# A change to a kernel

A Trainium2 kernel in Tile for eight cores. Each change is traced through the code before it is run; then its result is given, and at the end why.

## The inputs

From the reference program:

~~~python
kernel_name = 'mk_decoder_postln_d1_seqx_r4_c0ace6'
~~~

The reference program's inputs, by name, type and shape, before any split over the cores:

~~~text
x: bfloat16 [4, 512, 256]
ctx_512: bfloat16 [4, 1024, 128]
L0_attn_Wq: bfloat16 [256, 1024]
L0_attn_Wk: bfloat16 [256, 1024]
L0_attn_Wv: bfloat16 [256, 1024]
L0_attn_Wo: bfloat16 [1024, 256]
L0_attn_bo: bfloat16 [256]
L0_xattn_Wk: bfloat16 [256, 256]
L0_xattn_bk: bfloat16 [256]
L0_xattn_Wq: bfloat16 [256, 256]
L0_xattn_bq: bfloat16 [256]
L0_xattn_Wv: bfloat16 [256, 256]
L0_xattn_bv: bfloat16 [256]
L0_xattn_Wck: bfloat16 [128, 256]
L0_xattn_bck: bfloat16 [256]
L0_xattn_Wcq: bfloat16 [256, 256]
L0_xattn_bcq: bfloat16 [256]
L0_xattn_Wcv: bfloat16 [128, 256]
L0_xattn_bcv: bfloat16 [256]
L0_xattn_Wp: bfloat16 [256, 256]
L0_xattn_bp: bfloat16 [256]
L0_ffn_w1: bfloat16 [1024, 256]
L0_ffn_conv_w: bfloat16 [1024, 1, 3]
L0_ffn_conv_b: bfloat16 [1024]
L0_ffn_w2: bfloat16 [256, 1024]
~~~

## The kernel

This version passes the check below. Parts that the changes do not touch are left out, as marked.

~~~python
import ml_dtypes
import numpy as np
import concourse.bass as bass
import concourse.tile as tile
from concourse import mybir
from concourse.libnrt import (
    PhysicalAddress,
    get_dma_mask_from_physical,
    logical_to_physical_core_id,
)
BF = mybir.dt.bfloat16
F16 = mybir.dt.float16
F32 = mybir.dt.float32
ALU = mybir.AluOpType
ACTF = mybir.ActivationFunctionType
# ... lines 16 to 27 left out
def _peer(arm, dst_rank):
# ... lines 29 to 31 left out
    mask = get_dma_mask_from_physical(arm.pa.phys, phys)
    return pa.pnc, pa.rid, mask
def _constants():
    ident = np.eye(128, dtype=np.float32)
    e0 = np.zeros((128, 128), np.float32)
    e0[0, :] = 1.0
# ... lines 38 to 40 left out
    masks = np.zeros((2, 128, 2, 64), np.float32)
    i = np.arange(64)[:, None]
    c = np.arange(64)[None, :]
    for p in range(2):
        masks[p, :64, 0] = i <= c
# ... lines 46 to 52 stand in the diff
    nc = tc.nc
    out = outs[0]
    G = [list(range(8))]
    consts_np, masks_np = _constants()
    ctab = nc.inline_tensor(consts_np, name="ctab")
# ... lines 58 to 65 left out
    ):
# ... lines 67 to 69 left out
        xv = ins["x"][:, :, :].rearrange("b (a kb i two) d -> b two a i kb d", two=2, i=64, a=2)
# ... lines 71 to 77 left out
        def wload(eng, pid, name, key):
            w = t_([128, 2, 512], BF, name)
            eng.dma_start(
                out=w[:],
                in_=ins[key][:, :].rearrange("(k p) n -> p k n", p=128)[:, :, bass.ds((pid % 2) * 512, 512)],
# ... lines 83 to 85 left out
        wk = wload(nc.scalar, pid_ac, "wk", "L0_attn_Wk")
        wq = wload(nc.scalar, pid_ac, "wq", "L0_attn_Wq")
        load_xk(1)
        wv = wload(nc.sync, pid_sp, "wv", "L0_attn_Wv")
        msk = t_([128, 2, 64], BF, "msk")
        nc.gpsimd.dma_start(
            out=msk[:].rearrange("p a b -> p (a b)"), in_=mtab[bass.ds(pid_pl % 2, 1)].squeeze(0)
# ... lines 93 to 114 left out
        for i, nm in enumerate(["bcq", "bq", "bck", "bk", "bv", "bcv"]):
            nc.gpsimd.dma_start(out=bias[:, i, :], in_=ins[f"L0_xattn_{nm}"][:].rearrange("(g p) -> p g", p=128))
# ... lines 117 to 122 left out
        def wload2(eng, name, key):
            w = t_([128, 2, 256], BF, name)
            eng.dma_start(out=w[:], in_=ins[key][:, :].rearrange("(k p) n -> p k n", p=128))
            return w
        wcq = wload2(nc.sync, "wcq", "L0_xattn_Wcq")
        wq2 = wload2(nc.sync, "wq2", "L0_xattn_Wq")
# ... lines 129 to 165 left out
        V2 = [t_([128, 2, 16, 17], BF, f"V2{k}") for k in range(2)]
        for k in range(2):
            nc.gpsimd.memset(V2[k][:, :, :, 16:17], 1.0)
        ones32 = t_([128, 128], F32, "ones32")
        nc.gpsimd.memset(ones32[:], 1.0)
        cbp = t_([128, 1024], BF, "cbp")
        nc.gpsimd.memset(cbp[:], 0.0)
        nc.gpsimd.dma_start(out=cbp[0:1, :], in_=ins["L0_ffn_conv_b"][None, :])
        ident = cst[:, 0:128]
        e0 = cst[:, 128:256]
        hm = cst[:, 256:264]
        hmB = t_([128, 8, 128], BF, "hmB")
        nc.gpsimd.tensor_copy(out=hmB[:], in_=hm.rearrange("p (h o) -> p h o", o=1).to_broadcast([128, 8, 128]))
        ident16 = t_([128, 128], F16, "ident16")
        nc.gpsimd.tensor_copy(out=ident16[:], in_=ident)
        cnt = {"F": 0, "D": 0}
        def nextP(kind):
            cnt[kind] += 1
            bufs = PF if kind == "F" else PD
            return bufs[cnt[kind] % len(bufs)]
# ... lines 186 to 192 left out
        ):
# ... lines 194 to 198 left out
            def send(parts_fn):
                for arm in tc.SwitchCoreId([POOL], n=NARM):
                    r = arm.logical % 8
                    pnc, rid, mask = _peer(arm, r ^ 1)
                    for o, i, sem in parts_fn(r):
                        cc.remote_dma(o, i, remote_sem=sem, pid=pnc, routing_id=rid, dma_engine_mask=mask)
            def psS(name="S"):
                return ps.tile([128, 2, 512], F32, name=name, tag="S")
            def psO(shape, name="O"):
                return ps.tile(shape, F32, name=name, tag="O", bufs=2)
            def psT(shape, dt, name="T"):
                return ps.tile(shape, dt, name=name, tag="T", bufs=2)
            def vcopy(o, i):
                nc.vector.tensor_copy(out=o, in_=i)
            def scopy(o, i):
                nc.scalar.copy(out=o, in_=i)
            def warm(n):
                st = psT([128, 512], F32, "warm")
# ... lines 217 to 238 stand in the diff
                    P = nextP("F")
                    nc.scalar.activation(
                        out=P[:].rearrange("p a b -> p (a b)"),
                        in_=st[:].rearrange("p a b -> p (a b)"),
                        func=ACTF.Exp,
                        scale=scale,
                    )
                else:
                    P = nextP("D")
                    nc.scalar.activation(
                        out=P[:, :, 64:128],
                        in_=st[:].rearrange("p a (h c) -> p (a h) c", h=8),
                        func=ACTF.Exp,
# ... lines 252 to 264 stand in the diff
            xT = [t_([128, 2, 256], BF, f"xT{a}") for a in range(2)]
            def make_xT(a):
                tp = psT([128, 2, 256], BF)
                for k in range(2):
                    for kt in range(2):
                        nc.tensor.transpose(
                            tp[:, kt, k * 128 : k * 128 + 128], xk[a][:, k, kt * 128 : kt * 128 + 128], ident
                        )
                vcopy(xT[a][:], tp[:])
            def proj_bank(a, w, dst, bank, ce, st):
                for j in range(2):
                    hp = 2 * bank + j
                    for kt in range(2):
                        nc.tensor.matmul(
                            st[:, j], w[:, kt, hp * 128 : hp * 128 + 128], xT[a][:, kt], start=kt == 0, stop=kt == 1
                        )
                ce(dst[:, 2 * bank : 2 * bank + 2], st[:])
            def qflat(a):
                return QT[a][:].rearrange("p h k s i -> p h (k s i)")
            def projv(kb, ce):
                a, k = kb // 2, kb % 2
                st = psT([128, 512], F32, "projv")
                for kt in range(2):
                    nc.tensor.matmul(
                        st[:], xT[a][:, kt, k * 128 : k * 128 + 128], wv[:, kt], start=kt == 0, stop=kt == 1
# ... lines 290 to 309 stand in the diff
                        for h in range(2):
                            nc.tensor.matmul(
                                st[:, h, hp * 128 : hp * 128 + 128],
# ... lines 313 to 322 stand in the diff
                    for hp in range(4):
                        for h in range(2):
                            nc.tensor.matmul(
                                st[:, h].rearrange("p (s x c) -> p s x c", s=2, x=4)[:, :, hp, :],
# ... lines 327 to 335 stand in the diff
                if first:
                    Oc[key] = [psO([128, 4, 65]) for _ in range(2)]
                O = Oc[key]
                for j in range(8):
                    seg = (j % 2) * 4 + j // 2 if s is None else (j % 2) * 8 + s * 4 + j // 2
                    nc.tensor.matmul(
                        O[j // 4][:, j % 4, :],
                        P[:, seg, :],
                        V[kb][:, j, :],
                        start=first and j % 4 == 0,
                        stop=last and j % 4 == 3,
                    )
            def l1_norm(key):
                s, t = key
                O = Oc[key]
                On = work.tile([128, 8, 64], BF, name="On")
                for q in range(2):
# ... lines 353 to 355 left out
                    nc.vector.tensor_tensor(
                        out=On[:, 4 * q : 4 * q + 4],
                        in0=O[q][:, :, 0:64],
                        in1=r.to_broadcast([128, 4, 64]),
                        op=ALU.mult,
# ... lines 361 to 366 left out
            qzc = [[t_([128, 8, 128], BF, f"qzc{t}{g}") for g in range(2)] for t in range(2)]
            qzs = [[t_([128, 8, 128], BF, f"qzs{t}{g}") for g in range(2)] for t in range(2)]
            zz = [t_([128, 256], F32, f"zz{t}") for t in range(2)]
            st1 = {}
            def ln_stats(z, name):
# ... lines 372 to 376 left out
                nc.vector.tensor_scalar(out=rs[:], in0=mv[:, 1:2], scalar1=1e-5, scalar2=None, op0=ALU.add)
                nc.gpsimd.tensor_tensor(out=rs[:], in0=rs[:], in1=mhalf[:, 0:1], op=ALU.pow)
                return mv, rs
            def ln_apply(o, z, mv, rs):
                nc.vector.tensor_scalar(
                    out=o, in0=z, scalar1=mv[:, 0:1], scalar2=rs[:], op0=ALU.subtract, op1=ALU.mult
                )
            def transpose2(src):
                tp = psT([128, 2, 128], BF)
                for kt in range(2):
                    nc.tensor.transpose(tp[:, kt], src[:, kt * 128 : kt * 128 + 128], ident)
                return tp
            def g_qproj(wt, bi, t, qz):
                st = psT([128, 2, 128], F32, "q")
                qs = work.tile([128, 2, 128], BF, name="qs")
                for g in range(2):
                    for kt in range(2):
                        nc.tensor.matmul(
                            st[:, g], wt[:, kt, g * 128 : g * 128 + 128], x1To[t][:, kt], start=kt == 0, stop=kt == 1
                        )
                for g in range(2):
                    nc.vector.tensor_scalar(
                        out=qs[:, g], in0=st[:, g], scalar1=bias[:, bi, g : g + 1], scalar2=None, op0=ALU.add
                    )
                for g in range(2):
                    for q in range(2):
                        nc.vector.tensor_tensor(
                            out=qz[g][:, 4 * q : 4 * q + 4],
                            in0=qs[:, g : g + 1].to_broadcast([128, 4, 128]),
                            in1=hmB[:, 4 * q : 4 * q + 4],
                            op=ALU.mult,
                        )
# ... lines 409 to 414 stand in the diff
                OT = work.tile([128, 4, 128], BF, name="OT")
                vcopy(OT[:], tp[:])
                yield
                acc = psT([128, 256], F32, "acc")
                for hp in range(4):
                    nc.tensor.matmul(acc[:], OT[:, hp], wo[:, hp], start=hp == 0, stop=hp == 3)
                if s == 1:
                    snd = work.tile([128, 256], BF, name="snd")
                    vcopy(snd[:], acc[:])
                    send(lambda r: [(rcv1[t][:], snd[:], s_rcv1[t])])
                    cc.wait_inc(s_rcv1[t], 16, acquire=[rcv1[t][:]])
                    nc.gpsimd.tensor_tensor(out=xbr[:, t], in0=xb[:, t], in1=rcv1[t][:], op=ALU.add)
                    return
# ... lines 428 to 433 stand in the diff
                vcopy(x1To[t][:], tp[:])
                send(lambda r: [(x1Tp[t][:], x1To[t][:], s_x1[t])])
                cc.wait_inc(s_x1[t], 16, acquire=[x1Tp[t][:]])
                yield
# ... lines 438 to 443 stand in the diff
            def ctx_half(i, ce=vcopy):
                tp = psT([128, 512], BF)
                for k in range(4):
                    nc.tensor.transpose(tp[:, k * 128 : k * 128 + 128], ctx_sb[:, 4 * i + k], ident)
                ce(ctxT[i][:], tp[:])
            def ctx_k(g, i, act=False):
                st = psT([128, 512], F32, "kc")
                nc.tensor.matmul(st[:], wck[:, g * 128 : g * 128 + 128], ctxT[i][:], start=True, stop=True)
                if act:
                    nc.scalar.activation(out=KcT[g][i][:], in_=st[:], func=ACTF.Identity, bias=bias[:, 2, g : g + 1])
                else:
                    nc.vector.tensor_scalar(
                        out=KcT[g][i][:], in0=st[:], scalar1=bias[:, 2, g : g + 1], scalar2=None, op0=ALU.add
                    )
            def ctx_v(k2, ce=vcopy):
                st = psT([128, 2, 256], F32, "vc")
                for i in range(2):
                    kb = 2 * k2 + i
                    nc.tensor.matmul(
                        st[:, i], ctxT[kb // 4][:, (kb % 4) * 128 : (kb % 4) * 128 + 128], wcv[:], start=True, stop=True
                    )
                ce(Vc[k2][:, :, :, 0:16], st[:].rearrange("p a (h d) -> p a h d", h=16))
            def g_ctx(i):
                ctx_half(i)
                yield
                ctx_k(0, i)
                yield
                ctx_k(1, i)
                yield
                ctx_v(2 * i)
                yield
                ctx_v(2 * i + 1)
                yield
            def g_one(*fs):
                for f in fs:
                    f()
                    yield
            bpv = t_([128, 256], F32, "bpv")
            def g_bpv():
                bvs = t_([128, 2], BF, "bvs")
                nc.gpsimd.tensor_tensor(out=bvs[:], in0=bias[:, 4], in1=bias[:, 5], op=ALU.add)
                bvb = t_([128, 2, 128], BF, "bvb")
                nc.gpsimd.tensor_copy(
                    out=bvb[:], in_=bvs[:].rearrange("p (g o) -> p g o", o=1).to_broadcast([128, 2, 128])
                )
                yield
                st = psT([128, 256], F32, "bpv")
                for kt in range(2):
                    nc.tensor.matmul(st[:], bvb[:, kt], wp[:, kt], start=kt == 0, stop=kt == 1)
                nc.vector.tensor_tensor(out=bpv[:], in0=st[:], in1=bpb[:], op=ALU.add)
# ... lines 494 to 507 stand in the diff
            def pb(w, dst, bank, ce):
                return lambda: proj_bank(1, w, dst, bank, ce, psT([128, 2, 256], F32, "proj"))
            def finish(key):
                bgq.insert(0, g_l1(key, l1_norm(key)))
            bgq.append(
                g_one(
                    lambda: projv(0, vcopy),
                    pb(wq, qflat(1), 0, vcopy),
                    lambda: projv(1, vcopy),
# ... lines 517 to 532 stand in the diff
                    pb(wk, KT[1][:], 1, scopy),
                    lambda: projv(2, vcopy),
# ... lines 535 to 559 stand in the diff
                c0 = base + 16 * t
                r = Rall[:, c0 : c0 + 16].rearrange("p (h o) -> p h o", o=1)
                nc.vector.reciprocal(out=r, in_=O[:, :, 16:17])
                rb = r.to_broadcast([128, 16, 16])
                if first:
                    nc.vector.tensor_tensor(out=y[t][:], in0=O[:, :, 0:16], in1=rb, op=ALU.mult)
                else:
# ... lines 567 to 580 stand in the diff
                    Oc[key] = psO([128, 16, 17])
                O = Oc[key]
                for j in range(n):
                    nc.tensor.matmul(
                        O[:, h0 + j, :], P[:, j, :], vmat[:, h0 + j, :], start=first and j == 0, stop=last and j == n - 1
                    )
            def cross_step(t, kb, g, n_bg):
                def f(P):
                    l2_pv(P, ("c", t), Vc[kb // 2][:, kb % 2], 8 * g, 8, kb == 0 and g == 0, kb == 7 and g == 1)
# ... lines 590 to 596 stand in the diff
                    n_bg,
                )
            x1k = [t_([128, 2, 2, 2, 64], BF, f"x1k{t}") for t in range(2)]
            K2T = [[t_([128, 256], BF, f"K2T{g}{t}") for t in range(2)] for g in range(2)]
            def g_kv2(t):
                for kt in range(2):
                    nc.gpsimd.tensor_copy(
                        out=x1k[t][:, kt, :, 0, :], in_=x1To[t][:, kt].rearrange("p (k i) -> p k i", i=64)
                    )
                    nc.gpsimd.tensor_copy(
                        out=x1k[t][:, kt, :, 1, :], in_=x1Tp[t][:, kt].rearrange("p (k i) -> p k i", i=64)
                    )
                yield
                xf = x1k[t][:].rearrange("p t k s i -> p t (k s i)")
                st = psT([128, 2, 256], F32, "k2")
                for g in range(2):
                    for kt in range(2):
                        nc.tensor.matmul(
                            st[:, g], wk2[:, kt, g * 128 : g * 128 + 128], xf[:, kt], start=kt == 0, stop=kt == 1
                        )
                for g in range(2):
                    nc.vector.tensor_scalar(
                        out=K2T[g][t][:], in0=st[:, g], scalar1=bias[:, 3, g : g + 1], scalar2=None, op0=ALU.add
                    )
                yield
                st = psT([128, 2, 256], F32, "v2")
                for i in range(2):
                    for kt in range(2):
                        nc.tensor.matmul(
                            st[:, i], xf[:, kt, i * 128 : i * 128 + 128], wv2[:, kt], start=kt == 0, stop=kt == 1
# ... lines 627 to 659 stand in the diff
            wsrcs = [w1b[:], w2b[:].rearrange("p a b -> p (a b)")]
            wqi = [t_([128, 256], BF, f"wqi{i}") for i in range(2)]
            wtap = t_([128, 3, 256], BF, "wtap")
            wmine = t_([128, 1024], BF, "wmine")
            def g_wsum():
                for i in range(2):
                    nc.vector.tensor_reduce(
                        out=wsum[:, i : i + 1], in_=wsrcs[i], axis=AX.X, op=ALU.add, apply_absolute_value=True
                    )
                inc = cc.remote_dma_broadcast_einops(wsr[:], wsum[:], remote_sem=s_ws, repeat="R p f -> S p R f")
                cc.wait_inc(s_ws, inc, acquire=[wsr[:]])
                yield
            def g_ffn_weights():
                tot = psT([128, 16], F32, "tot")
                nc.tensor.matmul(tot[:], ones32[:], wsr[:].rearrange("p r f -> p (r f)"), start=True, stop=True)
                ws2 = t_([128, 2], F32, "ws2")
                nc.vector.tensor_reduce(
                    out=ws2[:], in_=tot[:].rearrange("p (r f) -> p f r", f=2), axis=AX.X, op=ALU.add
                )
                yield
                nc.vector.tensor_scalar(
                    out=wmean[:], in0=ws2[:], scalar1=1.0 / 262144, scalar2=1e-5, op0=ALU.mult, op1=ALU.max
                )
                yield
                nc.vector.tensor_scalar(out=thr[:, 0], in0=wmean[:], scalar1=0.5, scalar2=None, op0=ALU.mult)
                nc.vector.tensor_scalar(out=thr[:, 1], in0=wmean[:], scalar1=-0.5, scalar2=None, op0=ALU.mult)
                yield
                negs = []
                for i in range(2):
# ... lines 689 to 692 left out
                    negs.append(neg)
                yield
# ... lines 695 to 703 left out
                yield
                for j in range(3):
                    nc.vector.tensor_scalar(
                        out=wtap[:, j], in0=wqi[0][:], scalar1=cwb[:, j : j + 1], scalar2=None, op0=ALU.mult
                    )
                yield
                tp = psT([128, 8, 128], BF)
                for kt in range(2):
                    for j in range(3):
                        nc.tensor.transpose(tp[:, kt * 3 + j], wtap[:, j, kt * 128 : kt * 128 + 128], ident)
                for dt_ in range(2):
                    nc.tensor.transpose(tp[:, 6 + dt_], wqi[1][:, dt_ * 128 : dt_ * 128 + 128], ident)
                vcopy(wmine[:], tp[:].rearrange("p a b -> p (a b)"))
                inc = cc.remote_dma_broadcast_einops(wall[:], wmine[:], remote_sem=s_wall, repeat="R p f -> S p R f")
                cc.wait_inc(s_wall, inc, acquire=[wall[:]])
                yield
            x2 = [t_([128, 256], F32, f"x2{t}") for t in range(2)]
            xqT = [t_([128, 128, 2], BF, f"xqT{t}") for t in range(2)]
            def g_l2_out(t):
                tp = transpose2(yb[t][:].rearrange("p h d -> p (h d)"))
                yT = work.tile([128, 2, 128], BF, name="yT")
                vcopy(yT[:], tp[:])
                yield
                acc = psT([128, 256], F32, "accp")
                for kt in range(2):
                    nc.tensor.matmul(acc[:], yT[:, kt], wp[:, kt], start=kt == 0, stop=kt == 1)
                z = work.tile([128, 256], F32, name="z2")
                nc.vector.tensor_tensor(out=z[:], in0=acc[:], in1=x1p[t][:], op=ALU.add)
                mv, rs = ln_stats(z[:], "2")
                zc = work.tile([128, 256], F32, name="zc")
                nc.vector.tensor_scalar(out=zc[:], in0=z[:], scalar1=mv[:, 0:1], scalar2=None, op0=ALU.subtract)
                am = work.tile([128, 5], F32, name="am")
                nc.vector.tensor_reduce(
# ... lines 737 to 742 stand in the diff
                nc.vector.reciprocal(out=am[:, 2:3], in_=am[:, 1:2])
                nc.vector.tensor_scalar(
                    out=am[:, 3:4], in0=am[:, 2:3], scalar1=rs[:], scalar2=127.0, op0=ALU.mult, op1=ALU.mult
                )
                nc.vector.tensor_scalar(
# ... lines 748 to 751 left out
                    op0=ALU.mult,
                    op1=ALU.mult,
# ... lines 754 to 756 left out
                nc.vector.tensor_scalar(
                    out=xr[:], in0=zc[:], scalar1=am[:, 3:4], scalar2=MAGIC, op0=ALU.mult, op1=ALU.add
                )
                nc.vector.tensor_scalar(
                    out=xq[:], in0=xr[:], scalar1=MAGIC, scalar2=am[:, 4:5], op0=ALU.subtract, op1=ALU.mult
                )
                yield
                tp = transpose2(xq)
                vcopy(xqT[t][:], tp[:].rearrange("p k c -> p c k"))
                def wparts(r):
                    o = (1 if r % 2 else 0) + 128 * t
                    return [(W[:, o : o + 128, :], xqT[t][:], s_w[t])]
                send(wparts)
# ... lines 770 to 826 stand in the diff
            for hh in range(2):
                ffn_mm(0, hh, 2)
            for hh in range(2):
                ffn_mm(1, hh, 0)
                ffn_mm(1, hh, 2)
            h2, hx = {}, {}
            def ffn_act(t):
                hm2 = work.tile([128, 2], F32, name="hm2")
# ... lines 835 to 846 stand in the diff
                    )
                hm_ = work.tile([128, 4], F32, name="hmx")
                nc.vector.tensor_tensor(out=hm_[:, 0:1], in0=hm2[:, 0:1], in1=hm2[:, 1:2], op=ALU.max)
                nc.vector.tensor_scalar(
                    out=hm_[:, 1:2], in0=hm_[:, 0:1], scalar1=2e-5, scalar2=1.0 / 127, op0=ALU.max, op1=ALU.mult
                )
                nc.vector.reciprocal(out=hm_[:, 2:3], in_=hm_[:, 1:2])
                nc.vector.tensor_scalar(
                    out=hm_[:, 3:4],
                    in0=hm_[:, 1:2],
                    scalar1=wmean[:, 1:2],
                    scalar2=0.5,
                    op0=ALU.mult,
                    op1=ALU.mult,
                )
# ... lines 862 to 868 stand in the diff
                    nc.vector.tensor_scalar(
                        out=hr[:], in0=h2[t, hh][:], scalar1=hx[t][:, 2:3], scalar2=MAGIC, op0=ALU.mult, op1=ALU.add
                    )
                    hrs.append(hr)
                for hh in range(2):
                    tp = psT([128, 4, 128], F16, "ht")
                    for ho in range(4):
                        nc.tensor.transpose(tp[:, ho], hrs[hh][:, ho * 128 : ho * 128 + 128], ident16[:])
                    hq = work.tile([128, 4, 128], BF, name=f"hq{hh}")
# ... lines 878 to 884 stand in the diff
                            stop=hh == 1 and ho == 3,
                        )
# ... lines 887 to 893 stand in the diff
                ln_apply(ob[:], z3[:], mv, rs)
                for arm in tc.SwitchCoreId([POOL], n=NARM):
                    r = arm.logical % 8
                    if r:
                        pnc, rid, mask = _peer(arm, 0)
                        cc.remote_dma(
                            Gt[t][:, r, :], ob[:], remote_sem=s_g[t], pid=pnc, routing_id=rid, dma_engine_mask=mask
# ... lines 901 to 920 left out
~~~

## The check

Each version is built for the chip and then run in the instruction-level simulator with its race detector on. The run must end, and the outputs must be finite and agree with the reference within bounds. A version can fail by a data race, a semaphore race, a deadlock, NaN or inf, wrong values, a read of memory that it has not written, or a refusal by the build. The simulator fills memory that was never written with NaN and refuses most reads of bytes that still belong to an earlier tile. Tile gives a tile its slot at its first write; tiles of one tag take their slots in the order in which the code first writes them, while other ready work may be reordered; a deadlock over slots is found when the kernel is built.

## Change 1, to the kernel above

~~~diff
--- before.py
+++ after.py
@@ -46,7 +46,6 @@
         masks[p, 64:, 0] = i <= c + p - 1
         masks[p, :64, 1] = i <= c - p
         masks[p, 64:, 1] = i <= c
-    masks = (masks - 1.0) * 1e9
     bf = ml_dtypes.bfloat16
     return np.concatenate([ident, e0, hm], 1).astype(bf), masks.reshape(2, 128, 128).astype(bf)
 def kernel(tc, ins, outs):
@@ -217,22 +216,25 @@
                 for i in range(n):
                     nc.tensor.matmul(st[:], wz[:, 0:128], wz[:], start=True, stop=True)
             bgq = []
-            turn = [0]
             def bg(n):
-                for _ in range(n):
-                    if not bgq:
+                for g in list(bgq):
+                    if n <= 0:
                         return
-                    turn[0] += 1
-                    g = bgq[turn[0] % min(2, len(bgq))]
                     try:
-                        next(g)
+                        cost = next(g)
                     except StopIteration:
                         bgq.remove(g)
+                        continue
+                    n -= 1 if cost is None else cost
+            def drain():
+                while bgq:
+                    bg(99)
             def run(g):
                 for _ in g:
                     pass
             pend = []
-            def step(score, kind, scale, pvs, n_bg):
+            now = [0]
+            def step(score, kind, scale, pvs, n_bg, mask=None):
                 st = psS()
                 score(st)
                 if kind == "F":
@@ -252,13 +254,30 @@
                         scale=scale,
                     )
                 bg(n_bg)
-                flush()
-                pend.extend([(f, P) for f in pvs])
+                flush(now[0])
+                lag = 1
+                if mask is not None:
+                    def apply(P):
+                        if kind == "F":
+                            v = P[:, :, 0:64]
+                            m = mask.rearrange("p (o c) -> p o c", o=1).to_broadcast([128, 8, 64])
+                        else:
+                            v = P[:, :, 64:128].rearrange("p (a s h) c -> p a s h c", a=2, s=2)
+                            m = mask
+                        if kind == "F":
+                            nc.vector.tensor_tensor(out=v, in0=v, in1=m, op=ALU.mult)
+                        else:
+                            for a in range(2):
+                                nc.vector.tensor_tensor(out=v[:, a], in0=v[:, a], in1=m, op=ALU.mult)
+                    pend.append((now[0] + 1, apply, P))
+                    lag = 2
+                pend.extend([(now[0] + lag, f, P) for f in pvs])
+                now[0] += 1
                 return P
-            def flush():
-                todo = list(pend)
-                pend.clear()
-                for f, P in todo:
+            def flush(upto=1 << 30):
+                todo = [e for e in pend if e[0] <= upto]
+                pend[:] = [e for e in pend if e[0] > upto]
+                for _, f, P in sorted(todo, key=lambda e: e[0]):
                     f(P)
             KT = [t_([128, 4, 256], BF, f"KT{a}") for a in range(2)]
             QT = [t_([128, 4, 2, 2, 64], BF, f"QT{a}") for a in range(2)]
@@ -290,20 +309,8 @@
                     )
                 ce(V[kb][:, :, 0:64], st[:].rearrange("p (h d) -> p h d", h=8))
             Rall = t_([128, 96], F32, "Rall")
-            def mask_full(st, m):
-                for bank in range(2):
-                    nc.tensor.matmul(
-                        st[:, bank].rearrange("p (h c) -> p h c", h=4)[:, :, 0:64],
-                        ident,
-                        m.rearrange("p (o c) -> p o c", o=1).to_broadcast([128, 4, 64]),
-                        start=False,
-                        stop=True,
-                    )
-            def mask_diag(st, m):
-                for bank in range(2):
-                    nc.tensor.matmul(
-                        st[:, bank].rearrange("p (a h c) -> p a h c", a=2, h=4), ident, m, start=False, stop=True
-                    )
+            def mask4(m, n):
+                return m.rearrange("p (s o) c -> p s o c", o=1).to_broadcast([128, n, 4, 64])
             def l1_score(s, kb, t):
                 def score(st):
                     for hp in range(4):
@@ -313,10 +320,8 @@
                                 KT[kb // 2][64 * h : 64 * h + 64, hp, (kb % 2) * 128 : (kb % 2) * 128 + 128],
                                 QT[t][64 * h : 64 * h + 64, hp, :, s, :],
                                 start=hp == 0,
-                                stop=kb != 2 * t and hp == 3,
+                                stop=hp == 3,
                             )
-                    if kb == 2 * t:
-                        mask_full(st, msk[:, s])
                 return score
             def l1_diag_score(t):
                 def score(st):
@@ -327,9 +332,8 @@
                                 KT[t][64 * h : 64 * h + 64, hp, 128:256],
                                 QT[t][64 * h : 64 * h + 64, hp, 1, :, :],
                                 start=hp == 0,
-                                stop=False,
+                                stop=hp == 3,
                             )
-                    mask_diag(st, msk[:].rearrange("p s (o c) -> p s o c", o=1).to_broadcast([128, 2, 4, 64]))
                 return score
             Oc = {}
             def l1_pv(P, key, kb, s, first, last):
@@ -409,6 +413,7 @@
                     yield
             def g_l1(key, On):
                 s, t = key
+                yield 0
                 tp = psT([128, 4, 128], BF)
                 for hp in range(4):
                     nc.tensor.transpose(tp[:, hp], On[:, 2 * hp : 2 * hp + 2].rearrange("p a b -> p (a b)"), ident)
@@ -428,6 +433,7 @@
                 nc.vector.tensor_tensor(out=zz[t][:], in0=acc[:], in1=xbr[:, t], op=ALU.add)
                 mv, rs = ln_stats(zz[t][:], "1")
                 yield
+                yield 0
                 x1b = work.tile([128, 256], BF, name="x1b")
                 ln_apply(x1b[:], zz[t][:], mv, rs)
                 tp = transpose2(x1b)
@@ -438,6 +444,9 @@
                 yield from g_qproj(wcq, 0, t, qzc[t])
                 x1 = work.tile([128, 256], F32, name="x1")
                 ln_apply(x1[:], zz[t][:], mv, rs)
+                if t == 0:
+                    yield
+                    yield from g_bpv()
                 nc.gpsimd.tensor_tensor(out=x1p[t][:], in0=x1[:], in1=bpv[:], op=ALU.add)
             ctxT = [t_([128, 512], BF, f"ctxT{i}") for i in range(2)]
             KcT = [[t_([128, 512], BF, f"KcT{g}{i}") for i in range(2)] for g in range(2)]
@@ -494,14 +503,10 @@
                 yield
             warm(11)
             make_xT(0)
-            stK, stQ = psS("pk"), psS("pq")
             for bank in range(2):
-                proj_bank(
-                    0, wk, KT[0][:], bank, scopy, stK[:, bank].rearrange("p (a b) -> p a b", a=2)
-                )
-                proj_bank(
-                    0, wq, qflat(0), bank, vcopy, stQ[:, bank].rearrange("p (a b) -> p a b", a=2)
-                )
+                pt = psT if bank == 0 else lambda sh, dt, nm: psO(sh, nm)
+                proj_bank(0, wk, KT[0][:], bank, scopy, pt([128, 2, 256], F32, "pk"))
+                proj_bank(0, wq, qflat(0), bank, vcopy, pt([128, 2, 256], F32, "pq"))
             make_xT(1)
             for t in range(2):
                 nc.gpsimd.tensor_tensor(out=xb[:, t], in0=xo[:, t], in1=bob[:], op=ALU.add)
@@ -517,16 +522,19 @@
                     pb(wq, qflat(1), 1, vcopy),
                 )
             )
-            step(l1_score(1, 0, 0), "F", 0.125, [lambda P: l1_pv(P, (1, 0), 0, None, True, False)], 1)
+            mf = [msk[:, s_] for s_ in range(2)]
+            md = mask4(msk[:], 2)
+            m2 = msk[:, 0:1, :].to_broadcast([128, 8, 64]).rearrange("p (s h) c -> p s h c", s=2)
+            step(l1_score(1, 0, 0), "F", 0.125, [lambda P: l1_pv(P, (1, 0), 0, None, True, False)], 1, mf[1])
             def d0(P):
                 l1_pv(P, (1, 0), 1, 1, False, True)
                 finish((1, 0))
-            PD0 = step(l1_diag_score(0), "D", 0.125, [d0], 2)
+            PD0 = step(l1_diag_score(0), "D", 0.125, [d0], 2, md)
             def f0(P):
                 l1_pv(P, (0, 0), 0, None, True, False)
                 l1_pv(PD0, (0, 0), 1, 0, False, True)
                 finish((0, 0))
-            step(l1_score(0, 0, 0), "F", 0.125, [f0], 2)
+            step(l1_score(0, 0, 0), "F", 0.125, [f0], 2, mf[0])
             bgq.append(
                 g_one(
                     pb(wk, KT[1][:], 0, scopy),
@@ -535,25 +543,24 @@
                     lambda: projv(3, vcopy),
                 )
             )
-            bgq.append(g_bpv())
             bgq.append(g_ctx(0))
-            def pv_t1(s, kb):
+            def pv_t1(s, kb, first):
                 def f(P):
-                    l1_pv(P, (s, 1), kb, None, kb == 0, False)
+                    l1_pv(P, (s, 1), kb, None, first, False)
                 return f
             for kb in range(3):
-                step(l1_score(1, kb, 1), "F", 0.125, [pv_t1(1, kb)], 3)
+                step(l1_score(1, kb, 1), "F", 0.125, [pv_t1(1, kb, kb == 0)], 2, mf[1] if kb == 2 else None)
             def d1(P):
                 l1_pv(P, (1, 1), 3, 1, False, True)
                 finish((1, 1))
-            PD1 = step(l1_diag_score(1), "D", 0.125, [d1], 3)
-            for kb in range(2):
-                step(l1_score(0, kb, 1), "F", 0.125, [pv_t1(0, kb)], 3)
+            PD1 = step(l1_diag_score(1), "D", 0.125, [d1], 2, md)
+            step(l1_score(0, 2, 1), "F", 0.125, [pv_t1(0, 2, True)], 2, mf[0])
+            step(l1_score(0, 0, 1), "F", 0.125, [pv_t1(0, 0, False)], 2)
             def f1(P):
-                l1_pv(P, (0, 1), 2, None, False, False)
+                l1_pv(P, (0, 1), 1, None, False, False)
                 l1_pv(PD1, (0, 1), 3, 0, False, True)
                 finish((0, 1))
-            step(l1_score(0, 2, 1), "F", 0.125, [f1], 3)
+            step(l1_score(0, 1, 1), "F", 0.125, [f1], 2)
             y = [t_([128, 16, 16], F32, f"y{t}") for t in range(2)]
             yb = [t_([128, 16, 16], BF, f"yb{t}") for t in range(2)]
             def l2_norm(O, t, base, first):
@@ -567,14 +574,10 @@
                     tmp = work.tile([128, 16, 16], F32, name="ytmp")
                     nc.vector.tensor_tensor(out=tmp[:], in0=O[:, :, 0:16], in1=rb, op=ALU.mult)
                     nc.vector.tensor_tensor(out=yb[t][:], in0=y[t][:], in1=tmp[:], op=ALU.add)
-            def l2_score(kmat, qz, mask):
+            def l2_score(kmat, qz):
                 def score(st):
                     for bank in range(2):
-                        nc.tensor.matmul(
-                            st[:, bank], kmat, qz[:, 4 * bank : 4 * bank + 4, :], start=True, stop=mask is None
-                        )
-                    if mask is not None:
-                        mask_full(st, mask)
+                        nc.tensor.matmul(st[:, bank], kmat, qz[:, 4 * bank : 4 * bank + 4, :], start=True, stop=True)
                 return score
             def l2_pv(P, key, vmat, h0, n, first, last):
                 if first:
@@ -590,7 +593,7 @@
                     if kb == 7 and g == 1:
                         l2_norm(Oc[("c", t)], t, 32, True)
                 step(
-                    l2_score(KcT[g][kb // 4][:, (kb % 4) * 128 : (kb % 4) * 128 + 128], qzc[t][g], None),
+                    l2_score(KcT[g][kb // 4][:, (kb % 4) * 128 : (kb % 4) * 128 + 128], qzc[t][g]),
                     "F",
                     0.25,
                     [f],
@@ -627,33 +630,30 @@
                         )
                 vcopy(V2[t][:, :, :, 0:16], st[:].rearrange("p a (h d) -> p a h d", h=16))
                 yield
-            def self_step(t, kb, g, n_bg):
+            def self_step(t, kb, g, n_bg, first, last):
                 def f(P):
-                    l2_pv(P, ("s", t), V2[kb // 2][:, kb % 2], 8 * g, 8, kb == 0 and g == 0, False)
+                    l2_pv(P, ("s", t), V2[kb // 2][:, kb % 2], 8 * g, 8, first, last)
+                    if last:
+                        l2_norm(Oc[("s", t)], t, 64, False)
                 step(
-                    l2_score(
-                        K2T[g][kb // 2][:, (kb % 2) * 128 : (kb % 2) * 128 + 128],
-                        qzs[t][g],
-                        msk[:, 0] if kb == 2 * t else None,
-                    ),
+                    l2_score(K2T[g][kb // 2][:, (kb % 2) * 128 : (kb % 2) * 128 + 128], qzs[t][g]),
                     "F",
                     0.25,
                     [f],
                     n_bg,
-                )
-            def self_diag_step(t, n_bg):
+                    msk[:, 0] if kb == 2 * t else None,
+                )
+            def self_diag_step(t, n_bg, last):
                 def score(st):
                     for g in range(2):
                         nc.tensor.matmul(
-                            st[:, g], K2T[g][t][:, 128:256], qzs[t][g][:, :, 64:128], start=True, stop=False
+                            st[:, g], K2T[g][t][:, 128:256], qzs[t][g][:, :, 64:128], start=True, stop=True
                         )
-                    mask_diag(
-                        st, msk[:, 0].rearrange("p (s o c) -> p s o c", s=1, o=1).to_broadcast([128, 2, 4, 64])
-                    )
                 def f(P):
-                    l2_pv(P, ("s", t), V2[t][:, 1], 0, 16, False, True)
-                    l2_norm(Oc[("s", t)], t, 64, False)
-                step(score, "D", 0.25, [f], n_bg)
+                    l2_pv(P, ("s", t), V2[t][:, 1], 0, 16, False, last)
+                    if last:
+                        l2_norm(Oc[("s", t)], t, 64, False)
+                step(score, "D", 0.25, [f], n_bg, m2)
             wsum = t_([128, 2], F32, "wsum")
             wmean = t_([128, 2], F32, "wmean")
             thr = t_([128, 2, 2], F32, "thr")
@@ -737,6 +737,7 @@
                     out=am[:, 0:1], in_=zc[:], axis=AX.X, op=ALU.max, apply_absolute_value=True
                 )
                 yield
+                yield 0
                 nc.vector.tensor_scalar(
                     out=am[:, 1:2], in0=am[:, 0:1], scalar1=rs[:], scalar2=1e-5, op0=ALU.mult, op1=ALU.max
                 )
@@ -770,57 +771,58 @@
                 cc.wait_inc(s_w[t], 16, acquire=[W[:]])
                 nc.vector.tensor_scalar(out=x2[t][:], in0=zc[:], scalar1=rs[:], scalar2=None, op0=ALU.mult)
                 yield
-            while len(bgq) > 1:
-                bg(1)
+            drain()
             bgq.append(g_ctx(1))
-            bgq.append(g_qproj(wq2, 1, 0, qzs[0]))
-            bgq.append(g_kv2(0))
-            bgq.append(g_wsum())
             for kb in range(8):
                 for g in range(2):
                     cross_step(0, kb, g, 2)
-            while bgq:
-                bg(1)
+                    if (kb, g) == (3, 1):
+                        bgq.append(g_qproj(wq2, 1, 0, qzs[0]))
+                        bgq.append(g_kv2(0))
+                        bgq.append(g_wsum())
+            drain()
             bgq.append(g_ffn_weights())
-            self_step(0, 0, 0, 1)
-            self_step(0, 0, 1, 1)
-            self_diag_step(0, 1)
-            bgq.append(g_qproj(wq2, 1, 1, qzs[1]))
-            bgq.append(g_kv2(1))
+            self_step(0, 0, 0, 1, True, False)
+            self_step(0, 0, 1, 1, False, False)
+            self_diag_step(0, 1, True)
             for kb in range(8):
                 for g in range(2):
                     cross_step(1, kb, g, 1)
                     if (kb, g) == (1, 0):
                         bgq.append(g_l2_out(0))
-            while bgq:
-                bg(1)
-            for kb in range(3):
+                    if (kb, g) == (4, 0):
+                        bgq.append(g_qproj(wq2, 1, 1, qzs[1]))
+                        bgq.append(g_kv2(1))
+            drain()
+            for g in range(2):
+                self_step(1, 2, g, 0, g == 0, False)
+            self_diag_step(1, 0, False)
+            for kb in range(2):
                 for g in range(2):
-                    self_step(1, kb, g, 0)
-            self_diag_step(1, 0)
+                    self_step(1, kb, g, 0, False, kb == 1 and g == 1)
             flush()
             stf = {}
             def ffn_mm(t, hh, j):
                 c0 = t * 128
-                st = stf[t]
                 for kt in range(2):
                     lhs = (W[:, c0 : c0 + 128, kt], xqT[t][:, :, kt], W[:, c0 + 1 : c0 + 129, kt])[j]
                     rhs = wall[:, hh * 4 : hh * 4 + 4, (kt * 3 + j) * 128 : (kt * 3 + j) * 128 + 128]
-                    nc.tensor.matmul(st[:, hh], lhs, rhs, start=False, stop=(kt == 1 and j == 2))
+                    nc.tensor.matmul(stf[t, hh], lhs, rhs, start=False, stop=(kt == 1 and j == 2))
             def ffn_bias(t, hh):
-                nc.tensor.matmul(stf[t][:, hh], e0, cbp[:, hh * 512 : hh * 512 + 512], start=True, stop=False)
+                nc.tensor.matmul(stf[t, hh], e0, cbp[:, hh * 512 : hh * 512 + 512], start=True, stop=False)
+            warm(4)
             lo = g_l2_out(1)
             next(lo)
             next(lo)
-            stf[0] = psS("ffn")
+            sb = [psS("ffn") for _ in range(2)]
             for hh in range(2):
+                stf[0, hh] = sb[hh][:, 0]
                 ffn_bias(0, hh)
                 ffn_mm(0, hh, 1)
                 ffn_mm(0, hh, 0)
-            stf[1] = psS("ffn")
             for hh in range(2):
+                stf[1, hh] = psO([128, 512], "ffn")[:]
                 ffn_bias(1, hh)
-            next(lo)
             run(lo)
             for hh in range(2):
                 ffn_mm(1, hh, 1)
@@ -835,12 +837,12 @@
                 ths = []
                 for hh in range(2):
                     th = work.tile([128, 512], F32, name=f"th{hh}")
-                    nc.scalar.activation(out=th[:], in_=stf[t][:, hh], func=ACTF.Tanh, scale=0.5)
+                    nc.scalar.activation(out=th[:], in_=stf[t, hh], func=ACTF.Tanh, scale=0.5)
                     ths.append(th)
                 for hh in range(2):
                     h2[t, hh] = work.tile([128, 512], F32, name=f"h2{hh}")
                     nc.vector.scalar_tensor_tensor(
-                        out=h2[t, hh][:], in0=ths[hh][:], scalar=1.0, in1=stf[t][:, hh], op0=ALU.add, op1=ALU.mult
+                        out=h2[t, hh][:], in0=ths[hh][:], scalar=1.0, in1=stf[t, hh], op0=ALU.add, op1=ALU.mult
                     )
                     nc.vector.tensor_reduce(
                         out=hm2[:, hh : hh + 1], in_=h2[t, hh][:], axis=AX.X, op=ALU.max, apply_absolute_value=True
@@ -862,7 +864,7 @@
                 hx[t] = hm_
             fo = {}
             def ffn_quant(t):
-                fo[t] = psO([128, 256], "fo")
+                fo[t] = sb[t][:, 1, 0:256]
                 hrs = []
                 for hh in range(2):
                     hr = work.tile([128, 512], F16, name=f"hr{hh}")
@@ -878,7 +880,7 @@
                     nc.scalar.activation(out=hq[:], in_=tp[:], func=ACTF.Copy, bias=-MAGIC)
                     for ho in range(4):
                         nc.tensor.matmul(
-                            fo[t][:],
+                            fo[t],
                             hq[:, ho],
                             wall[:, hh * 4 + ho, 768:1024],
                             start=hh == 0 and ho == 0,
@@ -887,7 +889,7 @@
             def ffn_out(t):
                 z3 = work.tile([128, 256], F32, name="z3")
                 nc.vector.scalar_tensor_tensor(
-                    out=z3[:], in0=fo[t][:], scalar=hx[t][:, 3:4], in1=x2[t][:], op0=ALU.mult, op1=ALU.add
+                    out=z3[:], in0=fo[t], scalar=hx[t][:, 3:4], in1=x2[t][:], op0=ALU.mult, op1=ALU.add
                 )
                 mv, rs = ln_stats(z3[:], "3")
                 ob = t_([128, 256], BF, f"ob{t}")
~~~

### Trace

1. Hunks in order.
 - `_constants`: masks become 0/1 instead of 0/-1e9 (`mtab`, tile `msk`).
 - `bg`: loops over `list(bgq)` once per call, with a cost per yield; `drain` is new; `turn` goes.
 - `step`/`flush`: entries in `pend` carry a due step; a masked step multiplies P on VectorE one step later, and its PV runs two steps later.
 - `mask_full`/`mask_diag` matmuls are removed; `stop` flags move; `mask4` is new.
 - `g_l1`, `g_l2_out`: `yield 0` added; `g_bpv` moves into `g_l1` for t=0.
 - First projections: PSUM from tags T (bank 0) and O (bank 1) instead of S.
 - Layer 1: masks passed; `bg` budgets 3 become 2; (0,1) order becomes kb 2, 0, 1, diag.
 - `l2_score`, `self_step`, `self_diag_step`: masks moved, first/last explicit.
 - Main loops: `drain`, later appends, t=1 self order changed.
 - FFN: `stf` split per (t, hh), t=1 in tag O; `fo` in `sb[t][:, 1, 0:256]`.

2. Masks. Exp of the raw score times 0/1 gives the same numerator as exp of score plus -1e9. `V` carries a ones column used by the reciprocal, and the PV reads the masked P, so the denominator follows too. Shapes: for F, `P[:, :, 0:64]` is [128,8,64] against a broadcast [128,8,64]. For D, `P[:, :, 64:128]` splits as a=2, s=2, h=4, so `v[:, a]` is [128,2,4,64], matching `mask4(msk[:], 2)` and `m2`. All operands are SBUF bf16 on VectorE. Legal.

3. Accumulation flags. In `l1_score`, the first matmul of each bank h has `start=hp == 0`, and `stop=hp == 3` now ends it. Both banks keep one opening each; the removed mask matmuls only added to them. This closes on those flags.

4. Order of PVs, numbering the steps 0 to 9. Step 0 puts apply at 1 and PV(1,0) at 2. Step 1 (PD0): apply 2, d0 3. Step 2: apply 3, f0 4. Step 3: PV(1,1) kb 0 at 4. `flush(2)` runs PV(1,0) kb 0, `flush(3)` runs d0, which ends (1,0) and emits `l1_norm` at once; `flush(4)` runs f0 and then opens (1,1). Step 5 masked: PV at 7; d1 at 8; `pv_t1(0, 2, True)` at 9 ahead of `pv_t1(0, 0, False)`, also 9, by stable sort; f1 at 10. Each key's two O tiles are normalised before the next key opens. The accumulation order holds.

5. P buffers. P of step 2 is read by f0 in step 4, after the F writes of steps 3 and 4, so three F buffers are needed where two served before. The length of `PF` is in left-out lines, so nothing is concluded here.

6. Now `bg`. Question: does a call with n=2 still advance a single queued generator twice? The old loop `for _ in range(n)` picked a generator n times, so with one entry it did n nexts. The new `for g in list(bgq)` calls `cost = next(g)` once for each entry and then ends, whatever remains of n. With one entry, `bg(2)` does exactly one next.

7. Apply this to the first background list, one `g_one` with four items: `projv(0, vcopy)`, `pb(wq, qflat(1), 0, vcopy)`, `projv(1, vcopy)`, `pb(wq, qflat(1), 1, vcopy)`. `g_one` yields after each.
 - Step 0, `bg(1)`: `projv(0)`.
 - Step 1, `bg(2)`: one entry, so only `pb(..., 0)`, writing `QT[1]` hp 0 and 1.
 - Step 2, `bg(2)`: still one entry, because `finish((1, 0))` first runs inside d0, in step 3's flush. Only `projv(1)`.
 Three nexts in all; the old code had a budget of 1+2+2=5 and finished all four.

8. Step 3 is `step(l1_score(1, 0, 1), ...)`. `step` calls `score(st)` before `bg(n_bg)`. The score runs hp 0 to 3 with `QT[t][64 * h : 64 * h + 64, hp, :, s, :]`, t=1. Who has written hp 2 and 3? `proj_bank` writes `dst[:, 2 * bank : 2 * bank + 2]`, so only bank 1 does, and that is the fourth item, emitted by step 3's own `bg(2)`, after the score.

9. Could another line have written them? `QT` is made just before by `t_([128, 4, 2, 2, 64], BF, f"QT{a}")`; the pre-loop projections use `qflat(0)`, and nothing printed between fills `QT[1]`. Could reordering help? Dependencies follow the traced order, so the later `vcopy` into hp 2..3 is a write after the read and is held behind it. The matmuls with hp 2 and 3 therefore read half of `QT[1]`, 2 x 256 bf16 per partition, before any write on every schedule. The tile itself has its slot, since bank 0 was written in step 1.

10. Other background producers. `V[0]` comes in step 0, is read in `flush(2)`; `V[1]` in step 2, read in `flush(3)`. The second list: step 3 emits its first item, step 4 its second, so `KT[1]` is complete before step 5 reads it. `projv(2)` and `projv(3)` come in steps 5 and 6, read in `flush(7)` and `flush(8)`. `xbr[:, 0]` is written by `g_l1` for (1,0) in step 6, and read by (0,0) in step 7. These close with no slack.

11. Later phases. `g_ctx(1)` advances once per cross step: both `KcT[g][1]` by the third call, read from the ninth step. The remaining queues are emptied by `drain()`. `fo[0]` reuses bank 1 of `sb[0]`, which held `stf[0, 1]`? No: `stf[0, hh] = sb[hh][:, 0]`, so bank 1 of each S tile was unused, and its `start` clears nothing live.

12. Weighing: masks, flags and PV order hold; the PF count is unseen. The certain fault is step 3's score consuming `QT[1]` heads hp 2..3 before their only producer. It would give NaN scores from NaN-filled SBUF, but the first thing wrong is the read of unwritten bytes. The forecast is a failure by that read.

Verdict before the run: it reads memory that it has not written, or goes out of bounds (chance of passing: 6 in 100).

### Result

The version read memory that it had not written, or went out of bounds.

~~~text
concourse.bass_interp.WorkerFailure: Worker process crashed during simulation: 1 (exit code 1), 2 (exit code 1), 3 (exit code 1), 4 (exit code 1), 5 (exit code 1), 6 (exit code 1), 7 (exit code 1), 8 (exit code 1)
Worker 1 raised RuntimeError: Attempt to read data for sbuf tensor QT1_223 (id: 63) accessed memory that's uninitialized
(The other workers' errors are in this exception's `raised`, and on stderr.)
~~~

## Trying a fix

Steps 6 to 9 of the trace already found this. The message's `QT1_223` is `QT[1]`, whose heads hp 2 and 3 lack a writer before step 3's score. The repair must finish four items in calls of 1, 2 and 2, so the list becomes two generators.

~~~diff
--- before.py
+++ after.py
@@ -518,6 +518,10 @@
                 g_one(
                     lambda: projv(0, vcopy),
+                    lambda: projv(1, vcopy),
+                )
+            )
+            bgq.append(
+                g_one(
                     pb(wq, qflat(1), 0, vcopy),
-                    lambda: projv(1, vcopy),
                     pb(wq, qflat(1), 1, vcopy),
                 )
~~~

Now `bg(1)` emits `projv(0)`, the next `bg(2)` `projv(1)` and query bank 0, and the third drops the finished list and emits bank 1, before step 3 scores. `KT[1]` is then complete after step 4, and `V[2]` and `V[3]` precede their readers. No tile is added. The main risk is the unseen length of `PF`: f0 reads a P two F steps old, so two buffers would give wrong values. Chance of passing: 77 in 100.

The patched version passed the check.

The run confirms the order with step 0's budget of 1 kept; the patched version was not run on a chip. The patch cures the fault and gives up only the single list's emission order. "The repair must finish four items" is false: by step 3's score `projv(0)` and both query banks are due, but `projv(1)` could come in step 3's own `bg`, before `flush(3)` reads `V[1]`. The `PF` risk concerned left-out lines; the length of `PF` stays unseen.

## Why change 1 failed

The deciding rule is that bytes must be written before they are read, and it comes from the stated check. `step` runs `score(st)` before `bg(n_bg)`, so a producer of what the score reads has to be emitted before that step; its own `bg` comes too late for the score, though not for the PVs in its flush. The old `bg`, with n advances even for one entry, protected these lines. A chip's result would be wrong too: that step's scores of hp 2 and 3 come from leftover SBUF bytes.

The trace in hindsight. The forecast was right. Steps 6 to 8 decided it. Step 9 has a false count: "read half of `QT[1]`, 2 x 256 bf16 per partition". The score slices `hp, :, s, :`, one value of s, so it reads 2 x 128, a quarter of the tile; 2 x 256 is what the late projection would write. Step 10 ends with a false sentence, "These close with no slack": `V[0]` comes in step 0 and is first read in step 2's flush, and `projv(2)` and `projv(3)` each come two steps before their read. Only `KT[1]` and `xbr[:, 0]` come in the step just before theirs with no later call that would do. Step 5 rested on the left-out length of `PF` and said so; the failing run does not settle it, but the patched version keeps the same lags and passed the check.

To carry over. When a background scheduler changes from n advances per call to one pass over its queue, recount the advances with only one entry queued, and check that each producer is emitted before the first code that reads its output: before the step itself where its score reads it, and by the step's own call at the latest where only its flush does.
